# A change to a kernel

A Trainium2 kernel in raw Bass. Each change is traced through the code before it is run; then its result is given, and at the end why.

## The reference

~~~python
import numpy as np
import jax
import jax.numpy as jnp
def _softmax(x, axis=-1):
    return jax.nn.softmax(x, axis=axis)
def _gelu(x):
    return jax.nn.gelu(x, approximate=True)
def _silu(x):
    return jax.nn.silu(x)
def _sigmoid(x):
    return jax.nn.sigmoid(x)
def _layernorm(x, axis=-1, eps=1e-05):
    m = jnp.mean(x, axis=axis, keepdims=True)
    v = jnp.var(x, axis=axis, keepdims=True)
    return (x - m) / jnp.sqrt(v + eps)
def _scatter_add(tgt, idx, src, axis=0):
    return tgt.at[idx].add(src)
def _segment_sum(src, seg, n):
    return jax.ops.segment_sum(src, seg, n)
kernel_name = 'mk_cond_resid_d1_seqx_r2_b8e4bc'
def setup_inputs(seed: int=0):
    np.random.seed(seed)
    _w = jnp.asarray
    def _rec_inputs():
        import jax
        import jax.numpy as jnp
        _rk = jax.random.key(seed)
        x = 7.22e-05 + 1 * jax.random.normal(jax.random.fold_in(_rk, 1), (128, 128, 512), jnp.float32)
        _lenS = 128 - jax.random.randint(jax.random.fold_in(_rk, 7), (128,), 0, max(1, 128 // 4) + 1, jnp.int32)
        _lenS2 = 128 - jax.random.randint(jax.random.fold_in(_rk, 8), (128,), 0, max(1, 128 // 4) + 1, jnp.int32)
        cond_8 = jax.random.uniform(jax.random.fold_in(_rk, 11), (128, 8), jnp.float32, 0.0, 0.999837)
        return (x, cond_8)
    x, cond_8 = _rec_inputs()
    def _L0_cond_setup():
        import jax, jax.numpy as jnp
        import numpy as np
        key = jax.random.key(seed)
        k1, k2, k3, k4, k5 = jax.random.split(key, 5)
        B, N, T, O, G = (32, 128, 512, 512, 8)
        x = jax.random.normal(k1, (B, N, T), dtype=jnp.float32)
        y = jax.random.uniform(k2, (B, G), dtype=jnp.float32)
        weight = jax.random.normal(k3, (G, O, T), dtype=jnp.float32) * (1.0 / np.sqrt(T))
        mask = jax.random.uniform(k4, (O, T), dtype=jnp.float32)
        bias = jax.random.normal(k5, (O,), dtype=jnp.float32)
        return {'x': x, 'y': y, 'weight': weight, 'mask': mask, 'bias': bias}
    _L0_cond_all = _L0_cond_setup()
    _L0_cond_in = {k: v for k, v in _L0_cond_all.items() if k in ('weight', 'mask', 'bias')}
    del _L0_cond_all
    return {'x': x, 'cond_8': cond_8, 'L0_cond_weight': _L0_cond_in['weight'], 'L0_cond_mask': _L0_cond_in['mask'], 'L0_cond_bias': _L0_cond_in['bias']}
def reference(x, cond_8, L0_cond_weight, L0_cond_mask, L0_cond_bias):
    import jax
    import jax.numpy as jnp
    def _L0_cond_ref(x, y, weight, mask, bias):
        import jax, jax.numpy as jnp
        import numpy as np
        masked_w = weight * mask[None, :, :]
        w_bot = jnp.einsum('bg,got->bot', y, masked_w)
        return jnp.einsum('bnt,bot->bno', x, w_bot) + bias
    x = x + _L0_cond_ref(x, cond_8, L0_cond_weight, L0_cond_mask, L0_cond_bias)
    return x
_drawn_inputs = setup_inputs
def setup_inputs(seed=0):
    import zlib
    import numpy as np
    out = dict(_drawn_inputs(seed))
    spreads = {}
    factors = {}
    for name, (base, spread) in spreads.items():
        noise = np.random.default_rng([zlib.crc32(name.encode()), seed]).standard_normal(out[name].shape)
        drawn = base * np.exp(spread * noise) if base else spread * noise
        out[name] = jnp.asarray(drawn.astype(out[name].dtype))
    for name, factor in factors.items():
        out[name] = (out[name] * factor).astype(out[name].dtype)
    return out
~~~

## The kernel

This version passes the check below.

~~~python
import concourse.bass as bass
from concourse import mybir
from contextlib import ExitStack
NB, NN, NT, NO, NG = 128, 128, 512, 512, 8
P = 128
BB = 32
BATCHES = NB // BB
SLICE = 128
SLICES = NO // SLICE
KT = NT // P
OJ = 2
OG = 8
CO = OG * OJ
CS = SLICE // CO
ROWS = NG * OJ
QUAD = 2 * ROWS
PAIRED = ((0, 2), (2, 0))
PROD = 6
KROWS = PROD * ROWS
BANK = 512
CW = OG * P
LC = 2
RING = (8, 4)
GB = BANK // NN
GROUPS = BB // GB
UNITS = BATCHES * SLICES
CHUNKS = KT * CS
LOADS = CHUNKS // LC
BURST = CHUNKS // GROUPS
PIECES = SLICES * KT
HW = CW // 2
HALVES = 2 * PIECES
EARLY = 15
RAW = (5, 3)
PARTS = (6, 2)
MK = 2
XPRE = 4
Y_AT = 3
START = 7
EACH = 2
S1B = 4
S2B = 4
Y_STEPS = 5 + 3 * OJ
X_AT = [2 + 17 * g // 10 for g in range(GROUPS)]
def cond_resid_kernel(nc: bass.Bass, x, w, mask, y, bias, pick, out, scratch):
    fp32 = mybir.dt.float32
    bf16 = mybir.dt.bfloat16
    ALU = mybir.AluOpType
    ACT = mybir.ActivationFunctionType
    assert HW == BANK and BB * OJ * OG == BANK and BURST == S1B
    tasks = []
    emitted = {"first": 0, "rest": 0, "store": 0}
    def advance(kind, n):
        n = min(n, HALVES)
        tasks.extend((kind, h) for h in range(emitted[kind], n))
        emitted[kind] = max(emitted[kind], n)
    def duplicate(c):
        tasks.extend(("dup", m) for m in range(c // LC, min(c + BURST, UNITS * CHUNKS) // LC))
    def stage1(c):
        tasks.extend(("s1", c + i) for i in range(BURST))
    def prepare(n):
        for _ in range(n):
            h = emitted["first"]
            advance("store", h - 1)
            advance("rest", h)
            advance("first", h + 1)
    prepare(Y_AT)
    tasks.append(("y", 0))
    prepare(START - Y_AT)
    duplicate(0)
    for c in range(0, CHUNKS, BURST):
        stage1(c)
        duplicate(c + BURST)
        if c % CS + BURST == CS:
            prepare(EACH)
    alone = emitted["rest"]
    for g in range(UNITS * GROUPS):
        c = (g + GROUPS) * BURST
        h = emitted["first"]
        if c < UNITS * CHUNKS:
            stage1(c)
        advance("rest", h)
        advance("first", h + 1)
        duplicate(c + BURST)
        advance("store", h)
        advance("rest", h + 1)
        tasks.append(("s2", g))
    ctx = ExitStack()
    with ctx:
        def sb(name, shape, dt):
            return ctx.enter_context(nc.sbuf_tensor(name, shape, dt))
        def sem(name):
            return ctx.enter_context(nc.semaphore(name))
        WB = KT * BB * SLICE
        wbot = [sb(f"wbot{i}", [P, WB], fp32) for i in range(2)]
        xs = sb("xs", [P, BB, KT, NN], fp32)
        wring = sb("wring", [KROWS, RING[1], LC * CW], bf16)
        ydiag = sb("ydiag", [KROWS, NB, OJ], bf16)
        mask_sb = sb("mask_sb", [P, KT, SLICE], fp32)
        bias_sb = sb("bias_sb", [P, SLICES], fp32)
        def wtile(u):
            return wbot[u % 2][:, :].rearrange("p (k b o) -> p k b o", k=KT, b=BB)
        def staged(g):
            u, gg = divmod(g, GROUPS)
            return wtile(u)[:, KT - 1, gg * GB:(gg + 1) * GB, :]
        words = LC * CW // 2
        assert RING[0] * words <= WB // 2
        ring = ([wbot[1][0:KROWS, i * words:(i + 1) * words].bitcast(bf16) for i in range(RING[0])],
                [wring[:, i, :] for i in range(RING[1])])
        def load_slot(m):
            late = m >= LOADS
            at, n = m - (LOADS if late else 0), RING[late]
            return ring[late][at % n], at % n + (RING[0] if late else 0), at // n + 1, m - n if at >= n else None
        room = [WB // 2]
        def early(words):
            room[0] += words
            assert room[0] <= WB
            return wbot[1][:, room[0] - words:room[0]]
        raw = ([early(HW) for _ in range(RAW[0])],
               [sb(f"raw{i}", [P, HW], fp32)[:, :] for i in range(RAW[1])])
        parts = ([early(3 * HW // 2).bitcast(bf16).rearrange("p (j c) -> p j c", j=3) for _ in range(PARTS[0])],
                 [sb(f"parts{i}", [P, 3, HW], bf16)[:, :, :] for i in range(PARTS[1])])
        def slot(ring, h):
            late = h >= EARLY
            h0 = EARLY if late else 0
            n = len(ring[late])
            return ring[late][(h - h0) % n], h - n if h - n >= h0 else None
        y_rep = wbot[0][0:KROWS, 0:NB]
        y_rest = wbot[0][0:KROWS, NB:2 * NB]
        y_sum = wbot[0][0:KROWS, 2 * NB:4 * NB].rearrange("p (o b) -> p o b", o=OJ)
        pick_sb = wbot[0][0:KROWS, 7 * NB:7 * NB + 3 * OJ]
        y_bf = [wbot[0][0:KROWS, (4 + i) * NB:(4 + i) * NB + NB // 2].bitcast(bf16) for i in range(3)]
        ps1 = [ctx.enter_context(nc.psum_tensor(f"ps1_{i}", [P, BANK], fp32)) for i in range(S1B)]
        ps2 = [ctx.enter_context(nc.psum_tensor(f"ps2_{i}", [P, BANK], fp32)) for i in range(S2B)]
        s_const = sem("s_const")
        s_raw = [sem(f"s_raw{i}") for i in range(RAW[0] + RAW[1])]
        s_mask = [sem(f"s_mask{i}") for i in range(KT // MK)]
        s_w1 = sem("s_w1")
        s_rest = sem("s_rest")
        s_restp = sem("s_restp")
        s_w2 = sem("s_w2")
        s_w3 = sem("s_w3")
        s_scr = [sem(f"s_scr{i}") for i in range(HALVES)]
        s_y = sem("s_y")
        s_wring = [sem(f"s_wring{i}") for i in range(sum(RING))]
        s_pair = [sem(f"s_pair{i}") for i in range(sum(RING))]
        s_dup = [sem(f"s_dup{i}") for i in range(2)]
        s_s1 = sem("s_s1")
        s_ev = sem("s_ev")
        s_x = [sem(f"s_x{i}") for i in range(GROUPS)]
        s_s2 = sem("s_s2")
        s_o = sem("s_o")
        s_out = [sem(f"s_out{i}") for i in range(2)]
        block = ctx.enter_context(nc.Block())
        def scratch_written(eng, h):
            eng.wait_ge(s_scr[h], 16)
        def raw_loaded(eng, h):
            late = h >= EARLY
            h0 = EARLY if late else 0
            i, turn = (h - h0) % RAW[late], (h - h0) // RAW[late]
            eng.wait_ge(s_raw[i + (RAW[0] if late else 0)], 16 * (turn + 1))
        def load_raw(eng, h):
            dst, before = slot(raw, h)
            if before is not None:
                eng.wait_ge(s_w3, before + 1)
            late = h >= EARLY
            i = (h - (EARLY if late else 0)) % RAW[late] + (RAW[0] if late else 0)
            eng.dma_start(dst, w[h // 2, :, h % 2 * HW:(h % 2 + 1) * HW]).then_inc(s_raw[i], 16)
        def duplicate_quadrant(eng, m, copy):
            at, i, turn, _ = load_slot(m)
            eng.wait_ge(s_wring[i], 16 * turn)
            copy(at[2 * QUAD:KROWS, :], at[0:QUAD, :]).then_inc(s_dup[m % 2], 1)
        def subtract_w1(eng, h, done):
            src = slot(raw, h)[0]
            raw_loaded(eng, h)
            eng.wait_ge(s_w1, h + 1)
            eng.tensor_tensor(src, src, slot(parts, h)[0][:, 0, :], ALU.subtract).then_inc(done, 1)
        def rest_made(eng, h):
            if h < alone:
                eng.wait_ge(s_rest, h + 1)
            else:
                eng.wait_ge(s_restp, h - alone + 1)
        @block.sync
        def _(eng):
            def load_mask(u, i):
                if u:
                    eng.wait_ge(s_ev, (u - 1) * CHUNKS + (i + 1) * MK * CS)
                eng.dma_start(mask_sb[:, i * MK:(i + 1) * MK, :], mask[u % SLICES, :, i * MK:(i + 1) * MK, :])\
                   .then_inc(s_mask[i], 16)
            def load_chunks(m):
                u, c = divmod(m * LC, CHUNKS)
                k, c = divmod(c, CS)
                piece = (u % SLICES) * KT + k
                if u < SLICES:
                    scratch_written(eng, 2 * piece)
                    scratch_written(eng, 2 * piece + 1)
                to, i, _, before = load_slot(m)
                if before is not None:
                    eng.wait_ge(s_s1, (before + 1) * LC)
                at, row = scratch[piece, 0, c:c + LC, :], CS * CW
                w1_w2 = bass.AP(tensor=at.tensor, offset=at.offset, ap=[[row, QUAD], [1, LC * CW]])
                w1_w3 = bass.AP(tensor=at.tensor, offset=at.offset,
                                ap=[[row, ROWS], [2 * ROWS * row, 2], [1, LC * CW]])
                eng.dma_start(to[0:QUAD, :], w1_w2).then_inc(s_wring[i], 16)
                eng.dma_start(to[QUAD:2 * QUAD, :], w1_w3).then_inc(s_pair[i], 16)
            def load_x(batch, g):
                if batch:
                    eng.wait_ge(s_o, (SLICES * batch - 1) * GROUPS + g + 1)
                eng.dma_start(xs[:, g * GB:(g + 1) * GB, :, :], x[batch, :, g * GB:(g + 1) * GB, :, :])\
                   .then_inc(s_x[g], 16)
            loaded = 0
            for loaded in range(RAW[0]):
                load_raw(eng, loaded)
                if loaded == 1:
                    load_x(0, 0)
            loaded += 1
            for at, rows, repeats in ((0, ROWS, OJ), (ROWS, ROWS, OJ), (QUAD, QUAD, 2 * OJ),
                                      (2 * QUAD, ROWS, OJ), (2 * QUAD + ROWS, ROWS, OJ)):
                eng.dma_start(y_rep[at:at + rows, :],
                              bass.AP(tensor=y.tensor, offset=y.offset,
                                      ap=[[NB, NG], [0, repeats], [1, NB]])).then_inc(s_const, 16)
            eng.dma_start(pick_sb, pick).then_inc(s_const, 16)
            load_mask(0, 0)
            load_mask(0, 1)
            eng.dma_start(bias_sb[:, :], bias).then_inc(s_const, 16)
            issued = 0
            for g in range(1, XPRE):
                load_x(0, g)
            for kind, i in tasks:
                if kind == "store":
                    while loaded < HALVES and (slot(raw, loaded)[1] is None or slot(raw, loaded)[1] <= i):
                        load_raw(eng, loaded)
                        loaded += 1
                if kind == "s1":
                    while issued < UNITS * LOADS and i >= LC * (issued + 1 - RING[issued >= LOADS]):
                        load_chunks(issued)
                        issued += 1
                    if i >= MK * CS and i % (MK * CS) == BURST:
                        load_mask(*divmod(i // (MK * CS) - 1 + KT // MK, KT // MK))
                if kind == "s2":
                    if i < GROUPS - XPRE:
                        load_x(0, i + XPRE)
                    for batch in range(1, BATCHES):
                        at = i - (batch * SLICES - 1) * GROUPS
                        if at in X_AT:
                            load_x(batch, X_AT.index(at))
        @block.gpsimd
        def _(eng):
            for kind, h in tasks:
                if kind == "rest":
                    src, to = slot(raw, h)[0], slot(parts, h)[0]
                    if h >= alone:
                        subtract_w1(eng, h, s_restp)
                    rest_made(eng, h)
                    eng.wait_ge(s_w2, h + 1)
                    eng.tensor_tensor(to[:, 2, :], src, to[:, 1, :], ALU.subtract).then_inc(s_w3, 1)
        @block.scalar
        def _(eng):
            def store_out(g):
                u, gg = divmod(g, GROUPS)
                eng.wait_ge(s_o, g + 1)
                eng.dma_start(out[u, :, gg * GB:(gg + 1) * GB, :], staged(g)).then_inc(s_out[u % 2], 16)
            for kind, i in tasks:
                if kind == "first":
                    to, before = slot(parts, i)
                    if before is not None:
                        scratch_written(eng, before)
                    raw_loaded(eng, i)
                    eng.activation(to[:, 0, :], slot(raw, i)[0], ACT.Copy).then_inc(s_w1, 1)
                if kind == "rest":
                    rest_made(eng, i)
                    eng.activation(slot(parts, i)[0][:, 1, :], slot(raw, i)[0], ACT.Copy).then_inc(s_w2, 1)
                if kind == "store":
                    eng.wait_ge(s_w3, i + 1)
                    eng.dma_start(scratch[i // 2].rearrange("j p c -> p j c")[:, :, i % 2 * HW:(i % 2 + 1) * HW],
                                  slot(parts, i)[0]).then_inc(s_scr[i], 16)
                if kind == "dup" and i % 2 == 1:
                    duplicate_quadrant(eng, i, lambda to, src: eng.activation(to, src, ACT.Copy))
                if kind == "s2" and i:
                    store_out(i - 1)
            store_out(UNITS * GROUPS - 1)
            for i in range(2):
                eng.wait_ge(s_out[i], 16 * GROUPS * (UNITS // 2))
            for h in range(HALVES):
                scratch_written(eng, h)
        @block.vector
        def _(eng):
            steps = [0]
            def step(ins):
                steps[0] += 1
                ins.then_inc(s_y, 1)
                eng.wait_ge(s_y, steps[0])
            def block_diagonal_y():
                eng.wait_ge(s_const, 16 * 7)
                step(eng.tensor_copy(y_bf[0], y_rep))
                step(eng.tensor_tensor(y_rest, y_rep, y_bf[0], ALU.subtract))
                step(eng.tensor_copy(y_bf[1], y_rest))
                step(eng.tensor_tensor(y_rest, y_rest, y_bf[1], ALU.subtract))
                step(eng.tensor_copy(y_bf[2], y_rest))
                for o in range(OJ):
                    step(eng.tensor_scalar(y_sum[:, o, :], y_bf[0], pick_sb[:, o:o + 1], None, ALU.mult))
                    step(eng.scalar_tensor_tensor(out=y_sum[:, o, :], in0=y_bf[1],
                                                  scalar=pick_sb[:, OJ + o:OJ + o + 1],
                                                  in1=y_sum[:, o, :], op0=ALU.mult, op1=ALU.add))
                    step(eng.scalar_tensor_tensor(out=ydiag[:, :, o], in0=y_bf[2],
                                                  scalar=pick_sb[:, 2 * OJ + o:2 * OJ + o + 1],
                                                  in1=y_sum[:, o, :], op0=ALU.mult, op1=ALU.add))
                assert steps[0] == Y_STEPS
            for kind, i in tasks:
                if kind == "y":
                    block_diagonal_y()
                if kind == "rest" and i < alone:
                    subtract_w1(eng, i, s_rest)
                if kind == "dup" and i % 2 == 0:
                    duplicate_quadrant(eng, i, eng.tensor_copy)
                if kind == "s1":
                    u, c = divmod(i, CHUNKS)
                    k, c = divmod(c, CS)
                    eng.wait_ge(s_s1, i + 1)
                    eng.wait_ge(s_mask[k // MK], 16 * (u + 1))
                    if u >= 2 and k == KT - 1 and c == 0:
                        eng.wait_ge(s_out[u % 2], 16 * GROUPS * (u // 2))
                    if u >= 2 and k == 0 and c == 0:
                        eng.wait_ge(s_s2, GROUPS * (u - 1))
                    if u == 1 and k == KT // 2 and c == 0:
                        for h in range(EARLY):
                            scratch_written(eng, h)
                    outs = slice(c * CO, (c + 1) * CO)
                    m = mask_sb[:, k, outs].rearrange("p (g o) -> p g o", o=OJ)
                    eng.tensor_tensor(
                        wtile(u)[:, k, :, outs].rearrange("p b (g o) -> p g b o", o=OJ),
                        ps1[i % S1B][:, :].rearrange("p (g b o) -> p g b o", g=OG, o=OJ),
                        m.unsqueeze(2).to_broadcast([P, OG, BB, OJ]), ALU.mult).then_inc(s_ev, 1)
                if kind == "s2":
                    u, gg = divmod(i, GROUPS)
                    sl = u % SLICES
                    eng.wait_ge(s_s2, i + 1)
                    eng.scalar_tensor_tensor(
                        out=staged(i), in0=ps2[i % S2B][:, :].rearrange("p (b n) -> p b n", b=GB),
                        scalar=bias_sb[:, sl:sl + 1], in1=xs[:, gg * GB:(gg + 1) * GB, sl, :],
                        op0=ALU.add, op1=ALU.add).then_inc(s_o, 1)
        @block.tensor
        def _(eng):
            for kind, i in tasks:
                if kind == "s1":
                    m, batch = i // LC, i // CHUNKS // SLICES
                    if i == 0:
                        eng.wait_ge(s_y, Y_STEPS)
                    at, j, turn, _ = load_slot(m)
                    if i % LC == 0:
                        eng.wait_ge(s_wring[j], 16 * turn)
                        eng.wait_ge(s_pair[j], 16 * turn)
                        eng.wait_ge(s_dup[m % 2], m // 2 + 1)
                    if i >= S1B:
                        eng.wait_ge(s_ev, i - S1B + 1)
                    for og in range(OG):
                        cols, row = BB * OJ, (i % LC) * CW + og * P
                        ins = eng.matmul(ps1[i % S1B][:, og * cols:(og + 1) * cols],
                                         at[:, row:row + P],
                                         ydiag[:, batch * BB:(batch + 1) * BB, :]
                                         .rearrange("p b o -> p (b o)"), start=True, stop=True)
                    ins.then_inc(s_s1, 1)
                if kind == "s2":
                    u, gg = divmod(i, GROUPS)
                    if gg == 0:
                        eng.wait_ge(s_ev, (u + 1) * CHUNKS)
                    eng.wait_ge(s_x[gg], 16 * (u // SLICES + 1))
                    if i >= S2B:
                        eng.wait_ge(s_o, i - S2B + 1)
                    for b in range(GB):
                        for k in range(KT):
                            ins = eng.matmul(ps2[i % S2B][:, b * NN:(b + 1) * NN],
                                             wtile(u)[:, k, gg * GB + b, :], xs[:, gg * GB + b, k, :],
                                             start=(k == 0), stop=(k == KT - 1))
                    ins.then_inc(s_s2, 1)
def kernel(x, cond_8, L0_cond_weight, L0_cond_mask, L0_cond_bias):
    import numpy as np
    import concourse.bacc as bacc
    from concourse.bass_utils import run_bass_kernel_spmd
    fp32 = mybir.dt.float32
    nc = bacc.Bacc("TRN2", target_bir_lowering=False, num_devices=1, dynamic_dma_scratch_size=64)
    a = {
        "x": np.asarray(x).reshape(BATCHES, BB, NN, KT, P).transpose(0, 4, 1, 3, 2),
        "w": np.asarray(L0_cond_weight).reshape(NG, SLICES, CS, OG, OJ, KT, P)
        .transpose(1, 5, 0, 4, 2, 3, 6).reshape(PIECES, P, CW),
        "mask": np.asarray(L0_cond_mask).reshape(SLICES, SLICE, KT, P).transpose(0, 3, 2, 1),
        "y": np.asarray(cond_8).T,
        "bias": np.asarray(L0_cond_bias).reshape(SLICES, SLICE).T,
    }
    pick = np.zeros((KROWS, 3, OJ), np.float32)
    for r in range(QUAD):
        pick[r, 0, r % OJ] = 1
        pick[QUAD + r, PAIRED[r % 2][1], r // 2 % OJ] = 1
        pick[2 * QUAD + r, 1, r % OJ] = 1
    a["pick"] = pick.reshape(KROWS, 3 * OJ)
    arrays, aps = {}, {}
    for name, v in a.items():
        arrays[f"in_{name}"] = v = np.ascontiguousarray(v)
        aps[name] = nc.dram_tensor(f"in_{name}", v.shape, mybir.dt.from_np(v.dtype), kind="ExternalInput").ap()
    out = nc.dram_tensor("out", (UNITS, SLICE, BB, NN), fp32, kind="ExternalOutput").ap()
    scratch = nc.dram_tensor("w_parts", (PIECES, 3, P, CW), mybir.dt.bfloat16, kind="Internal").ap()
    cond_resid_kernel(nc, aps["x"], aps["w"], aps["mask"], aps["y"], aps["bias"], aps["pick"],
                      out, scratch)
    r = run_bass_kernel_spmd(nc, [arrays], core_ids=[0])
    got = r.results[0]["out"].reshape(BATCHES, SLICES, SLICE, BB, NN)
    return np.ascontiguousarray(got.transpose(0, 3, 4, 1, 2)).reshape(NB, NN, NO)
~~~

## The check

Each version is built for the chip and then run in the instruction-level simulator with its race detector on. The run must end, and the outputs must be finite and agree with the reference within bounds. A version can fail by a data race, a semaphore race, a deadlock, NaN or inf, wrong values, a read of memory that it has not written, or a refusal by the build. The simulator fills memory that was never written with NaN and refuses most reads of bytes that still belong to an earlier tile.

## Change 1, to the kernel above

~~~diff
--- before.py
+++ after.py
@@ -30,13 +30,13 @@
 PIECES = SLICES * KT
 HW = CW // 2
 HALVES = 2 * PIECES
-EARLY = 15
+EARLY = 12
 RAW = (5, 3)
 PARTS = (6, 2)
 MK = 2
 XPRE = 4
 Y_AT = 3
-START = 7
+START = 4
 EACH = 2
 S1B = 4
 S2B = 4
~~~

### Trace

1. The diff has two hunks' worth of edits in one block. `EARLY = 15` becomes 12: it moves the boundary in `slot`, `raw_loaded` and `load_raw` (raw and parts buffers, `s_raw` indices) and shortens the `for h in range(EARLY)` wait before unit 1 writes `wbot[1]`. `START = 7` becomes 4: it shortens `prepare(START - Y_AT)` from 4 trips to 1, which alters the order of the shared task list and also `alone`.

2. EARLY: do the buffers still fit and stay covered? Early storage in `wbot[1]` starts at word 8192 and takes 5 * 512 + 6 * 768 = 7168 words, ending at 15360 of 16384, unchanged. Halves 12..31 now use `raw0..2` and `parts0..1`, none of them inside `wbot`. Their first uses give `before = None`, as 12 - 3 < 12 and 12 - 2 < 12, and the buffers are untouched by then.

3. Is the shorter wait enough? Unit 1 at `k == KT // 2` starts overwriting words 8192 and up. Only halves 0..11 live there, and `scratch_written(eng, h)` for h in 0..11 covers each one's raw reads and parts reads, since the store waits on `s_w3`. The count of `s_raw` is per region: late index i gets `16 * (turn + 1)` on `s_raw[5 + i]`, the same formula in load and wait. This hunk closes.

4. START: the task list by hand. A trip of `prepare` with first = h advances store to h - 1, rest to h, first to h + 1. Trips h = 0, 1, 2, then y, then h = 3. So before `duplicate(0)` the lists hold first 0..3, rest 0..2, store 0..1. With START = 7 the last trip was h = 6, giving stores 0..4.

5. Next tasks: `duplicate(0)` gives dup 0, 1. At c = 0: s1 0..3, then `duplicate(4)` gives dup 2, 3, with no prepare as 0 + 4 is not 8. At c = 4: s1 4..7, then `duplicate(8)` gives dup 4, 5, and only then `prepare(EACH)`, whose trips h = 4 and h = 5 emit store 2 and store 3.

6. What does dup 5 need? It is odd, so the scalar queue runs `duplicate_quadrant`, with `eng.wait_ge(s_wring[i], 16 * turn)`. `load_slot(5)` gives i = 5, turn 1, so it waits for load 5 from sync. In `load_chunks(5)`, `divmod(10, 32)` is u = 0, c = 10, then k = 1, piece = 1. Sync therefore waits `scratch_written(eng, 2)` and `scratch_written(eng, 3)` before issuing. Already `load_chunks(4)`, also piece 1, carries those waits.

7. Who increments `s_scr[2]`? Only the scalar queue's store task for half 2: `.then_inc(s_scr[i], 16)`. In the scalar program that DMA stands after dup 5. Can it be issued ahead? A wait stands on the issuing queue in program order, and the Trainium skill's page "DMA: Bandwidth & Descriptors" says a semaphore wait for a DMA happens on the issuing sequencer before dispatch. So scalar sits at dup 5 and never reaches store 2.

8. Could another route supply load 5? Sync at s1 task 0 runs `while ... i >= LC * (issued + 1 - RING[...])` with ring 8: issued 0..7 all satisfy it. Loads 0..3 are piece 0 and need halves 0 and 1, which are stored. Load 4 stops on `s_scr[2]`, initially 0. No other writer of that semaphore exists. The cycle is scalar dup 5, sync load 4 and 5, scalar store 2.

9. Did START = 7 escape it? Stores 0..4 preceded dup 5, covering halves 2 and 3. Dup 8 and 9 come at c = 12 and need piece 2, halves 4 and 5; the prepare at c = 4 brings stores 5 and 6, so they were ahead too. The lead of two stores there is exactly what is lost.

10. Does vector add a second stall? Dup 4 is even and waits on `s_wring[4]`, from load 4, so vector halts as well. PE reaches s1 8 and waits on the same load. Everything up to that point (y, dup 0..3, s1 0..7) has its inputs: load 3 is piece 0, and raw halves 5 and 6 are loaded at stores 0 and 1.

11. Remaining effects: `alone` becomes 3 + 2 * 4 = 11 in place of 14. Vector signals `s_rest` for h < 11 and gpsimd signals `s_restp` for h >= 11, with `rest_made` splitting at the same value, so that is consistent. Emission reaches first 12 before the unit loop, matching EARLY = 12. No new operand or size appears, so no build refusal on space is suggested.

12. Weighing: the EARLY half is sound, and no unordered access appears before the stall. The wait cycle of steps 6 to 8 holds on every schedule, early in unit 0. The forecast is that the run stops in a deadlock with scalar at dup 5 and sync at `s_scr[2]`.

Verdict before the run: it deadlocks (chance of passing: 2 in 100).

### Result

The version deadlocked.

~~~text
DeadlockException: Deadlock detected!
simulate(): machine quiescent with 7 timeline(s) still parked — deadlock:
  Core 0: SP waits for ACT, ACT waits for SP.
  Core 0: SP is stuck at I-91 (EventSemaphore, just before kernel.py:204): s_scr2 (Sem118) is 0 and must be >= 16. ACT I-1307 (DMACopy, kernel.py:275) would add 16, but comes 1 instruction after I-1305, where ACT is stuck.
  Core 0: ACT is stuck at I-1305 (Activation, kernel.py:278): s_wring5 (Sem154) is 0 and must be >= 16. SP I-96 (DMACopy, kernel.py:204) would add 16, but comes 4 instructions after I-91, where SP is stuck; 1 more instruction would add to it.
  Core 0: PE is stuck at I-4275 (EventSemaphore, just before kernel.py:358): s_wring4 (Sem153) is 0 and must be >= 16. SP I-92 (DMACopy, kernel.py:204) would add 16, but comes 1 instruction after I-91, where SP is stuck; 1 more instruction would add to it.
  Core 0: PL is stuck at I-1131 (EventSemaphore, just before kernel.py:256): s_rest (Sem112) is 3 and must be >= 4. DVE I-2110 (TensorTensor, kernel.py:177) would add 1, but comes 2 instructions after I-2107, where DVE is stuck; 7 more instructions would add to it.
  Core 0: DVE is stuck at I-2107 (TensorCopy, kernel.py:172): s_wring4 (Sem153) is 0 and must be >= 16. SP I-92 (DMACopy, kernel.py:204) would add 16, but comes 1 instruction after I-91, where SP is stuck; 1 more instruction would add to it.
~~~

## Trying a fix

Steps 5 to 8 found this cycle: SP parks at `s_scr2` 0 of 16 and ACT, one instruction before that DMA, at `s_wring5`. A repair must queue stores 2 and 3 before dup 5; moving `prepare(EACH)` ahead of the duplicate does so and keeps `START = 4`.

~~~diff
--- before.py
+++ after.py
@@ -71,7 +71,7 @@
     for c in range(0, CHUNKS, BURST):
         stage1(c)
-        duplicate(c + BURST)
         if c % CS + BURST == CS:
             prepare(EACH)
+        duplicate(c + BURST)
     alone = emitted["rest"]
     for g in range(UNITS * GROUPS):
~~~

Each prepare now queues the two stores of the next piece before its duplicates: halves 2 and 3, then 4 and 5, 6 and 7, 8 and 9. In the unit loop halves 10 and 11 are stored at g = 0, before dup 20. Sync runs ahead, so raw loads are the new risk; raw 6 and 8 are issued before loads 8 and 12 wait. The lead is tight but closes through piece 15, and buffer waits are unchanged. Chance of passing: 90 in 100.

The patched version passed the check.

The run confirms that the patched order ends without deadlock or race, with `EARLY = 12` and `START = 4` kept together; neither was tested alone, and nothing was run on a chip. The patch cures the fault. It gives up having dup 4 and 5, 8 and 9, 12 and 13, and 16 and 17 queued ahead of their `prepare(EACH)`. Putting stores 2 and 3 before dup 5 is needed but would not be enough alone: DVE's rest 3, which store 3 needs, must also precede dup 4.

## Why change 1 failed

The rule is that a wait holds its own queue and everything after it; the Trainium skill's page "DMA: Bandwidth & Descriptors" says that a DMA's semaphore wait happens on the issuing sequencer before dispatch. In the first kernel `START = 7` put stores 0..4 before the dups, which protected this order. The cycle depends on no timing, so a chip would hang too; not run there.

The trace in hindsight. The forecast was right, and by the real cause; steps 5 to 8 decided it. The result confirms step 10 on DVE and PE. One step has a false count. Step 9: "The lead of two stores there is exactly what is lost"; stores 0..4 shrink to 0..1, so three are lost (2, 3 and 4), of which dup 5 needs 2 and 3. The failing run stopped before unit 1 and did not test `EARLY = 12`. The patched version ran past that point and passed, which agrees with steps 2, 3 and 11.

To carry over. When a change shortens or reorders a shared task list, check for each task that waits on a load whether the stores feeding that load, and the steps that make their data, come before it wherever they share its queue, starting with the first load that needs a new piece. Then follow the waits through the other queues for a cycle.
